# A change to a kernel

A Trainium2 kernel in raw Bass. Each change is traced through the code before it is run; then its result is given, and at the end why.

## The inputs

From the reference program:

~~~python
kernel_name = 'mk_seq_preln_d2_jaxref_r8_2b0eb3'
~~~

The reference program's inputs, by name, type and shape:

~~~text
L0_attn_x: float32 [4, 1024, 128]
L0_attn_ln1_g: float32 [128]
L0_attn_ln1_b: float32 [128]
L0_attn_Wq: float32 [128, 1024]
L0_attn_bq: float32 [1024]
L0_attn_Wk: float32 [128, 1024]
L0_attn_bk: float32 [1024]
L0_attn_Wv: float32 [128, 1024]
L0_attn_bv: float32 [1024]
L0_attn_Wg: float32 [128, 1024]
L0_attn_bg: float32 [1024]
L0_attn_decay_logit: float32 [16]
L0_attn_Wo: float32 [1024, 128]
L0_attn_bo: float32 [128]
L0_attn_ln2_g: float32 [128]
L0_attn_ln2_b: float32 [128]
L0_attn_W1: float32 [128, 512]
L0_attn_b1: float32 [512]
L0_attn_W2: float32 [512, 128]
L0_attn_b2: float32 [128]
L0_ffn_Wg: float32 [128, 16]
L0_ffn_bg: float32 [16]
L0_ffn_bias: float32 [16]
L0_ffn_W1: float32 [16, 128, 256]
L0_ffn_b1: float32 [16, 256]
L0_ffn_W2: float32 [16, 256, 128]
L0_ffn_b2: float32 [16, 128]
L1_attn_Wq: float32 [128, 128]
L1_attn_bq: float32 [128]
L1_attn_Wk: float32 [128, 128]
L1_attn_bk: float32 [128]
L1_attn_Wv: float32 [128, 128]
L1_attn_bv: float32 [128]
L1_attn_Wo: float32 [128, 128]
L1_attn_bo: float32 [128]
L1_ffn_Wq: float32 [128, 128]
L1_ffn_bq: float32 [128]
L1_ffn_Wk: float32 [128, 128]
L1_ffn_bk: float32 [128]
L1_ffn_Wv: float32 [128, 128]
L1_ffn_bv: float32 [128]
L1_ffn_Wo: float32 [128, 128]
L1_ffn_bo: float32 [128]
L1_ffn_Wg: float32 [128, 8]
L1_ffn_bg: float32 [8]
L1_ffn_W1: float32 [8, 128, 512]
L1_ffn_b1: float32 [8, 512]
L1_ffn_W2: float32 [8, 512, 128]
L1_ffn_b2: float32 [8, 128]
L1_ffn_g1: float32 [128]
L1_ffn_be1: float32 [128]
L1_ffn_g2: float32 [128]
L1_ffn_be2: float32 [128]
~~~

## The kernel

This version passes the check below. Parts that the changes do not touch are left out, as marked.

~~~python
import numpy as np
import concourse.bass as bass
from concourse import mybir
from contextlib import ExitStack, contextmanager
F32 = mybir.dt.float32
F32R = mybir.dt.float32r
U32 = mybir.dt.uint32
ALU = mybir.AluOpType
ACT = mybir.ActivationFunctionType
AX = mybir.AxisListType
B, L, D = 4, 1024, 128
P = 128
NT = L // P
HALF = 512
NH = L // HALF
TPH = HALF // P
CH = 16 * 64 // P
FF = 512 // P
HEADS, DH = 16, 8
# ... lines 20 to 28 stand in the diff
                ("ln2_g", 1), ("ln2_b", 1), ("b1", FF),
                ("att0_bq", 1), ("att0_bk", 1), ("att0_bqr", 1), ("att0_bkr", 1),
                ("att1_bq", 1), ("att1_bk", 1), ("att1_bqr", 1), ("att1_bkr", 1)):
# ... lines 32 to 36 left out
GATES = {name: i for i, name in enumerate(("moe0_bg", "moe0_bias", "moe1_bg"))}
FIRST_LOADS = 12
INV = 8
PLACES = 8
# ... lines 41 to 47 stand in the diff
@contextmanager
def stage(nc, *names):
    with ExitStack() as ctx:
        sems = [ctx.enter_context(nc.semaphore(n)) for n in names]
# ... lines 52 to 54 left out
        first = 0
        for n in range(1, len(numbers) + 1):
            if n == len(numbers) or numbers[n] != numbers[n - 1] + 1:
                nc.gpsimd.sem_clear(range(numbers[first], numbers[n - 1] + 1))
                first = n
# ... lines 60 to 62 left out
    def link(ins):
        done[0] += 1
        ins.then_inc(sem, 1)
        eng.wait_ge(sem, done[0])
    return link
NORM = ("step", "var_ready", "std_ready", "tile_ready", "turned", "y_copied")
def norm_vector(dve, t, sems, src, dst, twice=None, row_gain=None, row_shift=None):
    step, var_ready, std_ready, tile_ready = sems[:4]
    link = chain(dve, step)
    ways = 1 if twice is None else 2
    var, std, rstd, tmp = (t[k][:, 0:ways, :] for k in ("var", "std", "rstd", "tmp"))
    for i in range(NT):
        last = dve.bn_stats(t["stats"][:, i, :], src[:, i, :])
    link(last)
    for i in range(NT):
        last = dve.bn_aggr(t["mv"][:, i, :], t["stats"][:, i, :])
    link(last)
    last = dve.tensor_scalar(t["var"][:, 0, :], t["mv"][:, :, 1], EPS, None, ALU.add)
    if twice is not None:
        last = dve.tensor_scalar(t["var"][:, 1, :], t["mv"][:, :, 1], 1 + EPS, EPS * EPS, ALU.mult, ALU.add)
# ... lines 83 to 89 left out
    for way, to in ((1, twice), (0, dst)):
# ... lines 91 to 101 left out
def norm_scalar_root(act, t, sems, ways=1):
    act.wait_ge(sems[1], 1)
    act.activation(t["std"][:, 0:ways, :], t["var"][:, 0:ways, :], ACT.Sqrt).then_inc(sems[2], 1)
def norm_scalar_copy(act, t, sems, dst_t, gain=None, shift=None, bank0=0):
    turned, y_copied = sems[4:6]
# ... lines 107 to 113 left out
def norm_tensor(pe, t, sems, dst, bank0=0):
# ... lines 115 to 129 left out
    with stage(nc, *NORM, "high", "w_high") as (block, *sems, high, w_high):
        @block.sync
        def _(sp):
            sp.wait_ge(t["first_loaded"], 16 * (FIRST_LOADS - 4))
        @block.vector
        def _(dve):
            norm_vector(dve, t, sems, t["x"](), t["xn"], twice=t["yn"])
            for i in range(4):
                dve.wait_ge(w_high, i + 1)
                dve.tensor_tensor(w.low[:, i, :], t["ffh"][:, i, :], w.high[:, i, :].bitcast(F32),
                                  ALU.subtract)
            take_low_inputs(dve, t, high)
        @block.scalar
        def _(act):
            norm_scalar_root(act, t, sems, 2)
            act.wait_ge(t["weights_loaded"], 16 * 4)
            for i in range(4):
                act.activation(w.high[:, i, :], t["ffh"][:, i, :], ACT.Copy).then_inc(w_high, 1)
            norm_scalar_copy(act, t, sems, t["y_f"], t["col"]("ln1_g"), t["col"]("ln1_b"))
            split_inputs(act, t, sems, high)
        @block.tensor
        def _(pe):
            norm_tensor(pe, t, sems, t["yn"])
def recurrence(nc, t, w):
    units = [(c, h) for c in range(CH) for h in range(NH)]
    NB, LAG, BANKS = 3, 2, 6
    psum, col = t["psum"], t["col"]
# ... lines 157 to 199 left out
            norm_scalar_copy(act, t, sems, t["y_t"], col("ln2_g"), col("ln2_b"))
# ... lines 201 to 228 left out
        def _(pool):
            pool.tensor_tensor(t["x2"][:, :, :], t["xn"][:, :, :], t["row"]("bo"), ALU.add).then_inc(x_added, 1)
            for u in range(len(units)):
                pool.wait_ge(scanned, u + 1)
                pool.wait_ge(dve_used, 2 * u + 2)
                if u >= NB:
                    pool.wait_ge(out_done, u - NB + 1)
                pool.tensor_tensor(t["gated"][:, u % NB, :], t["state"][:, u % 2, :], t["qg"][:, u % 2, :],
                                   ALU.mult).then_inc(gated, 1)
def feed_forward(nc, t, w):
    psum, col = t["psum"], t["col"]
# ... lines 240 to 258 left out
        def _(act):
            norm_scalar_root(act, t, sems, 2)
            for n in range(FF * NH):
                f, h = n // NH, n % NH
                act.wait_ge(hidden, n + 1)
                act.activation(t["ffh"][:, f, h * HALF:(h + 1) * HALF], psum[:, n % 4, :], ACT.Gelu,
                               bias=col("b1", f)).then_inc(gelued, 1)
            norm_scalar_copy(act, t, sems, t["y_f"], t["col"]("ln1_g"), t["col"]("ln1_b"), 4)
            split_inputs(act, t, sems, high)
        @block.gpsimd
        def _(pool):
            link = chain(pool, x_step)
            link(pool.tensor_tensor(t["x"](), t["x"](), t["x2"][:, :, :], ALU.add))
            link(pool.tensor_tensor(t["x"](), t["x"](), t["row"]("b2"), ALU.add))
        @block.vector
        def _(dve):
            norm_vector(dve, t, sems, t["x_next"](), t["xn"], twice=t["yn"])
            take_low_inputs(dve, t, high)
            dve.wait_ge(x_step, 2)
            for h in range(NH):
                dve.wait_ge(out_done, TPH * (h + 1))
                s = slice(h * TPH, (h + 1) * TPH)
                dve.tensor_tensor(t["x"](h * TPH, TPH), psum[:, 6 + h, :].rearrange("p (a d) -> p a d", d=D),
                                  t["x"](h * TPH, TPH), ALU.add)
def pick_two(dve, link, t, layer, E, to_exp, exped):
    lg, mx, ix, sel, wt, tmp = (t[k] for k in ("lg", "mx8", "ix8", "sel", "wt", "tmp2"))
# ... lines 285 to 293 left out
        last = dve.max(mx[:, i, :], lg[:, i, :])
    link(last)
    for i in range(B * NT):
        last = dve.max_index(ix[:, i, :], mx[:, i, :], lg[:, i, :])
# ... lines 298 to 309 left out
def route(nc, t, layer, E, tiles):
    psum, T, TE = t["psum"], B * NT, B * NT * E
    lg, sel, oh0, oh1, both, pos, cnt, upto = (t[k] for k in ("lg", "sel", "oh0", "oh1", "both", "pos", "cnt", "upto"))
# ... lines 313 to 315 left out
    with stage(nc, "step", "to_exp", "exped", "both_ready", "counted") as \
            (block, step, to_exp, exped, both_ready, counted):
        @block.scalar
        def _(act):
            act.wait_ge(to_exp, 1)
            if layer:
                act.activation(lg[:, :, :], lg[:, :, :], ACT.Exp).then_inc(exped, 1)
            else:
                act.activation(t["tmp2"][:, :, 1], t["tmp2"][:, :, 0], ACT.Exp).then_inc(exped, 1)
        @block.tensor
        def _(pe):
            pe.wait_ge(both_ready, 1)
            both_flat = both[:, :, :].rearrange("p t e -> p (t e)")
            pe.matmul(psum[:, 0, 0:TE], t["before"][:, :], both_flat, start=True, stop=True)
            pe.matmul(psum[:, 1, 0:TE], t["ones"][:, :], both_flat, start=True, stop=True).then_inc(counted, 1)
        @block.vector
        def _(dve):
# ... lines 333 to 355 left out
            dve.tensor_reduce(sel[:, :, 0], oh0[:, :, :], AX.X, ALU.add)
            link(dve.tensor_reduce(sel[:, :, 1], oh1[:, :, :], AX.X, ALU.add))
            row = [1, tiles, E]
            link(dve.tensor_tensor(t["ended"][:, 0:tiles, :], iota[0:1, 0:tiles].unsqueeze(2).to_broadcast(row),
# ... lines 360 to 365 stand in the diff
    link(dve.tensor_scalar(x, x, -float(3 * 2 ** 22), None, ALU.add))
def invert(nc, t, tiles):
    psum, T = t["psum"], B * NT
    sel, hi, lo, G = t["sel"], t["hi"], t["lo"], INV
    pairs = 2 * T
    flat = lambda a: a[:, :, :].rearrange("p t k -> p (t k)")
    with stage(nc, "step", "lo_ready", "hi_ready", "used") as (block, step, lo_ready, hi_ready, used):
        @block.vector
        def _(dve):
# ... lines 375 to 378 left out
            for c in range(pairs // G):
                if c >= 2:
                    dve.wait_ge(used, G * (c - 1))
                dve.tensor_tensor(t["lo_hot"][:, c % 2, :, :], t["iota"][:, 0:P].unsqueeze(1).to_broadcast([P, G, P]),
                                  flat(lo)[:, c * G:(c + 1) * G].unsqueeze(2).to_broadcast([P, G, P]),
# ... lines 384 to 402 stand in the diff
                if n % G == 0:
                    pe.wait_ge(lo_ready, n // G + 1)
                pe.wait_ge(hi_ready, n + 1)
# ... lines 406 to 447 stand in the diff
            def up(i):
                pe.wait_ge(x_ready, i + 1)
                pe.wait_ge(staged, i + 1)
                if i >= 2:
                    pe.wait_ge(activated, F * (i - 1))
                for f in range(F):
                    last = pe.matmul(psum[:, 2 + i % 2, f * P:(f + 1) * P],
                                     t["stage"][:, i % NST, W1 + f * P:W1 + (f + 1) * P], t["x_t"][:, i % 2, :],
                                     start=True, stop=True)
                last.then_inc(hidden, 1)
            def down(i):
                pe.wait_ge(activated, F * (i + 1))
                if i >= 2:
                    pe.wait_ge(y_ready, i - 1)
                for f in range(F):
                    last = pe.matmul(psum[:, 4 + i % 2, 0:P], t["hid"][:, i % 2, f, :],
# ... lines 464 to 479 stand in the diff
                for f in range(F):
                    act.activation(t["hid"][:, i % 2, f, :], psum[:, 2 + i % 2, f * P:(f + 1) * P], func,
                                   bias=t["stage"][:, i % NST, B1 + f:B1 + f + 1]).then_inc(activated, 1)
        @block.vector
        def _(dve):
            def x_copy(i):
                dve.wait_ge(turned, i + 1)
                if i >= 2:
                    dve.wait_ge(hidden, i - 1)
                dve.tensor_copy(t["x_t"][:, i % 2, :], psum[:, i % 2, 0:P]).then_inc(x_ready, 1)
# ... lines 490 to 524 stand in the diff
    with stage(nc, *NORM, "done", "logit_step", "stored") as (block, *sems, done, logit_step, stored):
        @block.sync
        def _(sp):
            sp.wait_ge(sems[3], NT)
            sp.dma_start(t["n_rows"][bass.ds(b * L, L), :].rearrange("(i p) d -> p i d", p=P),
                         t["xn"][:, :, :]).then_inc(stored, 16)
            sp.wait_ge(stored, 16)
        if layer == 1:
            @block.gpsimd
            def _(pool):
                pool.wait_ge(sems[3], NT)
                pool.tensor_copy(t["n_view"](), t["xn"][:, :, :])
        @block.scalar
        def _(act):
            norm_scalar_root(act, t, sems)
            norm_scalar_copy(act, t, sems, t["y_t"])
        @block.tensor
        def _(pe):
            norm_tensor(pe, t, sems, t["xn"])
            for i in range(NT):
                pe.wait_ge(sems[5], i // TPH + 1)
                last = pe.matmul(t["psum"][:, 2, i * E:(i + 1) * E], t["y_t"][:, i * P:(i + 1) * P],
                                 w.gate[layer][:, 0:E], start=True, stop=True)
            last.then_inc(done, 1)
        @block.vector
        def _(dve):
            norm_vector(dve, t, sems, src, t["xn"], row_gain=row_gain, row_shift=row_shift)
            v = t["lg"][:, bass.ds(b * NT, NT), :]
            dve.wait_ge(done, 1)
            dve.tensor_tensor(v, t["psum"][:, 2, 0:NT * E].rearrange("p (t e) -> p t e", e=E),
                              t["grow"](f"moe{layer}_bg", E), ALU.add).then_inc(logit_step, 1)
            if layer == 0:
                dve.wait_ge(logit_step, 1)
# ... lines 558 to 573 stand in the diff
        @block.vector
        def _(dve):
            combine(dve, t, b, copied, mixed, lambda i, n: xn[:, i:i + n, :], t["n_view"])
            norm_vector(dve, t, sems, xn, x2, row_gain=t["row"]("g2"), row_shift=t["row"]("be2"))
            dve.wait_ge(sems[3], NT)
            for h in range(NH):
                dve.tensor_tensor(x(h * TPH, TPH), x(h * TPH, TPH), x2[:, h * TPH:(h + 1) * TPH, :],
                                  ALU.add).then_inc(added, 1)
def attention_inputs(nc, t, w, layer, a, b):
# ... lines 583 to 604 stand in the diff
            for n, (k, h) in enumerate(jobs):
                if n >= 2:
                    pe.wait_ge(rot_used, n - 1)
                pe.wait_ge(sems[5], h + 1)
                for i, m in enumerate(((wq, wqr), (wk, wkr))[k]):
                    pe.matmul(psum[:, 2 * (n % 2) + i, :], m, t["y_t"][:, h * HALF:(h + 1) * HALF],
                              start=True, stop=True).then_inc(proj_done, 1)
            for i in range(NT):
                last = pe.matmul(psum[:, 4 + i // TPH, (i % TPH) * P:(i % TPH + 1) * P], t["y_t"][:, i * P:(i + 1) * P],
# ... lines 614 to 617 left out
        def _(dve):
# ... lines 619 to 621 left out
            for n, (k, h) in enumerate(jobs):
# ... lines 623 to 628 left out
                dve.scalar_tensor_tensor(a["ra"][:, n % 2, :], psum[:, 2 * (n % 2), :], col(f"att{layer}_b{name}"),
                                         t["cos"][:, s], ALU.add, ALU.mult).then_inc(rot_a, 1)
                dve.wait_ge(proj_done, 2 * n + 2)
                dve.scalar_tensor_tensor(a["rb"][:, n % 2, :], psum[:, 2 * (n % 2) + 1, :],
                                         col(f"att{layer}_b{name}r"), t["sin"][:, s],
                                         ALU.add, ALU.mult).then_inc(rot_used, 1)
                dve.wait_ge(rot_a, n + 1)
                dve.wait_ge(rot_used, n + 1)
                dve.tensor_tensor(a["rot"][:, n % 2, :], a["ra"][:, n % 2, :], a["rb"][:, n % 2, :],
                                  ALU.add).then_inc(summed, 1)
# ... lines 639 to 645 stand in the diff
        def _(pool):
            def take_low(n):
                k, h = jobs[n]
                s = slice(h * HALF, (h + 1) * HALF)
                hi, lo = ((a["qh"], a["ql"]), (a["kh"], a["kl"]))[k]
                pool.wait_ge(high, n + 1)
                if before:
# ... lines 653 to 663 stand in the diff
            norm_scalar_copy(act, t, sems, t["y_t"], bank0=6)
            for n, (k, h) in enumerate(jobs):
                s = slice(h * HALF, (h + 1) * HALF)
                act.wait_ge(summed, n + 1)
                if before:
                    act.wait_ge(stored, before)
                act.activation((a["qh"], a["kh"])[k][:, s], a["rot"][:, n % 2, :], ACT.Copy).then_inc(high, 1)
UN = GH * NT
NKF = 4
NP = 3 * GH
S_BANK, NS = 0, 3
M_BANK, NM = 3, 2
# ... lines 676 to 681 stand in the diff
    first = [("max", *divmod(u, UN)) for u in range(LEAD)]
    first.insert(UN, ("turn_max", 0, 0))
    for u in range(LEAD, GROUPS * UN):
# ... lines 685 to 696 left out
def attention(nc, t, w, layer, a):
    psum = t["psum"]
    first, plan = fill_plan()
    fills = first + [f for at in plan for f in at]
    number = {f: n for n, f in enumerate(fills)}
    by_act = [f[0] == "turn_o" for f in fills]
    nsteps = GROUPS * STEPS
    heads = ((2, 0), (3, 1))
# ... lines 705 to 738 stand in the diff
                store_maxima(g)
                if g + 3 < GROUPS:
                    load(g + 3)
        @block.tensor
        def _(pe):
# ... lines 744 to 752 left out
            def fill(f, parts=(0, 1)):
# ... lines 754 to 761 left out
                if kind == "max":
                    i, j = place(u)
# ... lines 764 to 772 stand in the diff
                    done = number["max", g, UN - 1] + 1
                    pe.wait_ge(used, done - sum(by_act[:done]))
                    pe.transpose(psum[0:UN, bank, 0:P], a["mx"][:, g % 2, :], t["ident"][:, :]).then_inc(filled, 1)
                elif kind == "turn_out":
                    pe.wait_ge(out_copied, NH * g + u + 1)
                    for i in range(TPH):
                        last = pe.transpose(psum[:, bank, i * P:(i + 1) * P], a["o_raw"][:, u, i * P:(i + 1) * P],
                                            t["ident"][:, :])
                    last.then_inc(filled, 1)
                elif kind == "turn_o":
                    done = number["turn_out", NG * g + NG - 1, u] + 1
                    pe.wait_ge(used, done - sum(by_act[:done]))
                    for i in range(TPH):
                        last = pe.transpose(psum[:, bank, i * P:(i + 1) * P], a["o"][:, u * TPH + i, :], t["ident"][:, :])
                    last.then_inc(filled, 1)
                else:
                    pe.wait_ge(o_copied, NH * g + u + 1)
                    for i in range(TPH):
                        c = (u * TPH + i) * P
                        last = pe.matmul(psum[:, bank, i * P:(i + 1) * P], t["y_t"][:, c:c + P], w.att[layer][5],
                                         start=True, stop=True)
                    last.then_inc(filled, 1)
            def score(s, j):
                g, (h, i) = s // STEPS, divmod(s % STEPS, NT)
                n = GH * s + j
                if s % STEPS == 0 and j == 0:
# ... lines 799 to 806 stand in the diff
                b, h0 = g // NG, (g % NG) * GH
                pe.wait_ge(exped, GH * (s + 1))
# ... lines 809 to 819 stand in the diff
                two = todo.pop(0) if todo and todo[0][0] == "max" else None
                score(s, 0)
# ... lines 822 to 841 left out
        def _(act):
# ... lines 843 to 864 left out
                    copy_o(s // (NG * STEPS) - 1)
            copy_out(GROUPS - 1, NH - 1)
# ... lines 867 to 874 stand in the diff
                    continue
                dve.wait_ge(filled, n + 1)
                if kind == "max":
                    i, j = place(u)
                    c = NT * j + i
                    dve.tensor_reduce(a["mx"][:, g % 2, c:c + 1], psum[:, bank:bank + 2, :].rearrange("p a d -> p (a d)"),
                                      AX.X, ALU.max).then_inc(used, 1)
# ... lines 882 to 902 left out
def build(nc, x_in, cols_in, rows_in, gates_in, ident_in, cos_in, sin_in, w0_in, wo_in, w1_in, w2_in,
          att_in, gate_in, consts_in, moe0_in, moe1_in, out):
    with ExitStack() as ctx:
        names = {}
        def sb(name, shape, dt=F32, where=ctx):
            names[name] = names.get(name, 0) + 1
            return where.enter_context(nc.sbuf_tensor(f"{name}_{names[name]}", shape, dt))
        t = {}
        t["psum"] = ctx.enter_context(nc.psum_tensor("psum", [P, 8, HALF], F32))
# ... lines 912 to 914 left out
        t["y_t"] = sb("y_t", [P, L])
# ... lines 916 to 918 left out
        t["parts"] = nc.dram_tensor("qk_parts", [B, 2, HEADS, ROWS_QK, L], F32).ap()
# ... lines 920 to 930 left out
        att = sb("att", [P, 2, 6, P])
        w.att = [[att[:, i, k, :] for k in range(6)] for i in range(2)]
        gate_w = sb("gate_w", [P, 2, 16])
# ... lines 934 to 944 stand in the diff
        with stage(nc, "loaded") as (block, loaded):
            @block.sync
            def _(sp):
                for to, of in ((x_all[:, 0:NT, :], x_v[:, 0:NT, :]), (cols[:, :], cols_in), (t["ident"][:, :], ident_in)):
                    sp.dma_start(to, of).then_inc(loaded, 16)
                sp.wait_ge(loaded, 48)
            @block.scalar
            def _(act):
                act.wait_ge(loaded, 48)
                lo, hi = COLS["decay"]
                act.activation(t["decay"][:, :], cols[:, lo:hi], ACT.Sigmoid)
# ... lines 956 to 962 left out
        with ExitStack() as scope:
# ... lines 964 to 976 left out
            for n, (to, of) in enumerate(loads):
                nc.sync.dma_start(to, of).then_inc(t["weights_loaded" if n < 4 else "first_loaded"], 16)
            load_experts(0)
            t["x"] = view(x_all, 0)
            recurrence_start(nc, t, w)
            with nc.Fori(0, B) as b:
# ... lines 983 to 990 stand in the diff
                    t[name] = sb(name, [P, T, E], where=scope)
                for name in ("cnt", "upto", "over"):
                    t[name] = sb(name, [P, E, T], where=scope)
# ... lines 994 to 998 left out
                t["mx8"], t["ix8"] = sb("mx8", [P, T, 8], where=scope), sb("ix8", [P, T, 8], U32, where=scope)
                t["sel"], t["tmp2"] = sb("sel", [P, T, 2], where=scope), sb("tmp2", [P, T, 2], where=scope)
                t["ended"], t["who"] = sb("ended", [1, tiles, E], where=scope), sb("who", [1, tiles], where=scope)
                t["expert_of"] = sb("expert_of", [1, tiles], U32, where=scope)
# ... lines 1003 to 1014 stand in the diff
                nc.sync.dma_start(consts[:, :], consts_in).then_inc(t["moe_loaded"], 16)
                with nc.Fori(0, B) as b:
                    t["x"], t["n_view"] = view(x_all, b), view(n_all, b)
                    prepare(b)
                for eng in (nc.vector, nc.tensor, nc.gpsimd):
# ... lines 1020 to 1044 stand in the diff
                    for name in ("qh", "ql", "kh", "kl"):
# ... lines 1046 to 1067 stand in the diff
                a["mx"] = sb("mx", [P, 2, UN], where=scope)
                a["m_row"] = sb("m_row", [UN, 2, P], F32R, where=scope)
                a["rs"] = sb("rs", [P, 2, TPH, GH], where=scope)
                a["sum"] = [view(target, b) for b in range(B)]
# ... lines 1072 to 1083 stand in the diff
def layout(i):
    def cols(a):
        return np.reshape(a, (-1, P)).T
# ... lines 1087 to 1112 left out
    att = []
    for wq, wk, wv, wo in ((i["L1_attn_Wq"].T, i["L1_attn_Wk"].T, i["L1_attn_Wv"].T, i["L1_attn_Wo"].T),
                           (i["L1_ffn_Wq"], i["L1_ffn_Wk"], i["L1_ffn_Wv"], i["L1_ffn_Wo"])):
        att.append(np.stack([wq, wk, swap(wq), swap(wk), wv, wo], 1))
    gate_w = np.zeros((P, 2, 16), np.float32)
    gate_w[:, 0, :], gate_w[:, 1, 0:8] = i["L0_ffn_Wg"], i["L1_ffn_Wg"]
    consts = np.zeros((P, NCONSTS), np.float32)
# ... lines 1120 to 1128 stand in the diff
        e = w1.shape[0]
        return np.concatenate([
            w1.transpose(1, 0, 2), np.reshape(np.reshape(w2, (e, -1, P, D)).transpose(2, 0, 1, 3), (P, e, -1)),
# ... lines 1132 to 1152 left out
~~~

## The check

Each version is built for the chip and then run in the instruction-level simulator with its race detector on. The run must end, and the outputs must be finite and agree with the reference within bounds. A version can fail by a data race, a semaphore race, a deadlock, NaN or inf, wrong values, a read of memory that it has not written, or a refusal by the build. The simulator fills memory that was never written with NaN and refuses most reads of bytes that still belong to an earlier tile. The race detector takes semaphore waits and drains, with what follows from them, as order. Queue order serves between TensorE's matmuls and transposes, except in the row-tile case below; on another engine it does not order a compute instruction's write after an earlier compute instruction's read, whatever the distance. It also counts as data races, when nothing orders them, two engines on one PSUM bank and 32-partition quadrant, reads included; two matmuls from different row tiles of one tiling mode into one bank and quadrant; and two Pool instructions in which different Q7 cores both read or both write the same 16 partitions, the cores being counted from each operand's start partition. A wait on an engine's compute instruction covers its earlier compute instructions. Most reads of SBUF or PSUM bytes last written under another tensor's name are refused, padding included.

## Change 1, to the kernel above

~~~diff
--- before.py
+++ after.py
@@ -20,9 +20,12 @@
 GH = 4
 NG = HEADS // GH
 GR = GH * DH
-VW = DH + 1
-ROWS_QK = 3 * DH
+VE = DH + 1
+VW = 32
+ROWS_QK = 3 * DH + 1
 PART_STORES = 6
+KT = 32
+KM = KT // GR
 EPS = 1e-5
 COLS, at = {}, 0
 for name, n in (("ln1_g", 1), ("ln1_b", 1), ("bq", CH), ("bk", CH), ("bv", CH), ("bg", CH), ("decay", CH),
@@ -41,7 +44,7 @@
 SLOT_TILES = 80
 CONSTS, at = {}, 0
 for name, n in (("iota", P), ("iota128", B * NT), ("keep", 16 * B * NT), ("before", P), ("ones", P),
-                ("place", 2 * B * NT), ("unfilled", SLOT_TILES)):
+                ("token", B * NT)):
     CONSTS[name] = (at, at + n)
     at += n
 NCONSTS = at
@@ -360,6 +363,7 @@
                                    end[0:1, 0:E].unsqueeze(1).to_broadcast(row), ALU.is_ge))
             link(dve.tensor_reduce(t["who"][:, 0:tiles], t["ended"][:, 0:tiles, :], AX.X, ALU.add))
             dve.tensor_scalar(t["expert_of"][:, 0:tiles], t["who"][:, 0:tiles], float(E - 1), None, ALU.min)
+            dve.tensor_copy(t["slot_of"][:, :, :], sel[:, :, :])
 def floor(dve, link, x, lowest):
     link(dve.tensor_scalar(x, x, -lowest, None, ALU.add))
     link(dve.tensor_scalar(x, x, float(3 * 2 ** 22), None, ALU.add))
@@ -384,19 +388,11 @@
                                   ALU.is_equal).then_inc(lo_ready, 1)
                 for n in range(c * G, (c + 1) * G):
                     dve.tensor_scalar(t["hi_hot"][:, n % (2 * G), 0:tiles], t["iota"][:, 0:tiles],
-                                      flat(hi)[:, n:n + 1], t["place"][:, n:n + 1],
+                                      flat(hi)[:, n:n + 1], t["token"][:, n // 2:n // 2 + 1],
                                       ALU.is_equal, ALU.mult).then_inc(hi_ready, 1)
             dve.wait_ge(used, pairs)
-            v, place, token = psum[:, 2, 0:tiles], t["place_f"][:, 0:tiles], t["token_f"][:, 0:tiles]
-            link(dve.tensor_scalar(token, v, -1.0, 0.0, ALU.add, ALU.max))
-            link(dve.tensor_scalar(token, token, 0.5, None, ALU.mult))
-            floor(dve, link, token, 0.25)
-            link(dve.tensor_scalar(place, v, 0.0, None, ALU.is_equal))
-            link(dve.tensor_tensor(place, place, t["unfilled"][:, 0:tiles], ALU.mult))
-            link(dve.tensor_tensor(place, place, v, ALU.add))
-            link(dve.tensor_scalar(place, place, -1.0, None, ALU.add))
-            dve.tensor_copy(t["token_of"][:, 0:tiles], token)
-            dve.tensor_copy(t["place_of"][:, 0:tiles], place)
+            link(dve.tensor_scalar(t["token_f"][:, 0:tiles], psum[:, 2, 0:tiles], -1.0, 0.0, ALU.add, ALU.max))
+            dve.tensor_copy(t["token_of"][:, 0:tiles], t["token_f"][:, 0:tiles])
         @block.tensor
         def _(pe):
             for n in range(pairs):
@@ -406,42 +402,35 @@
                 last = pe.matmul(psum[:, 2, 0:tiles], t["lo_hot"][:, (n // G) % 2, n % G, :],
                                  t["hi_hot"][:, n % (2 * G), 0:tiles], start=(n == 0), stop=(n == pairs - 1))
                 last.then_inc(used, 1)
-def expert_tiles(nc, t, it, KT, F, func):
+def expert_tiles(nc, t, tiles, F, func):
     psum, W1, W2, B1 = t["psum"], 0, F * P, 2 * F * P
     B2 = B1 + F
     NX, NST = PLACES, 3
-    with stage(nc, "indices", "staged", "turned", "x_ready", "hidden", "activated", "y_done", "y_ready") as \
-            (block, indices, staged, turned, x_ready, hidden, activated, y_done, y_ready):
-        def moved(sems, counts, i):
-            n = i % NX
-            turns = len(range(n, KT, NX))
-            return sems[n], it * (16 * turns) + (counts[n] + 16 * (i // NX + 1))
+    with stage(nc, "staged", "turned", "x_ready", "hidden", "activated", "y_done", "y_ready",
+               *(f"stored{i}" for i in range(NX))) as \
+            (block, staged, turned, x_ready, hidden, activated, y_done, y_ready, *stored):
+        gathered, gathers = t["gathered"], list(t["gathers"])
+        for i in range(NX):
+            t["gathers"][i] += 16 * len(range(i, tiles, NX))
         @block.gpsimd
         def _(pool):
-            pool.tensor_copy(t["token_now"][:, 0:KT], t["token_of"][:, bass.ds(it * KT, KT)]).then_inc(indices, 1)
-            pool.tensor_copy(t["place_now"][:, 0:KT], t["place_of"][:, bass.ds(it * KT, KT)]).then_inc(indices, 1)
-            pool.wait_ge(indices, 2)
-            def gather(i):
+            for i in range(tiles):
                 if i >= NX:
                     pool.wait_ge(turned, i - NX + 1)
                 pool.indirect_dma_start(t["x_in"][:, i % NX, :], None, t["n_rows"],
-                                        bass.IndirectOffsetOnAxis(ap=t["token_now"][:, i:i + 1], axis=0))\
-                    .then_inc(t["gathered"][i % NX], 16)
-            for i in range(NX - 1):
-                gather(i)
-            for i in range(KT):
-                if i + NX - 1 < KT:
-                    gather(i + NX - 1)
-                pool.wait_ge(y_ready, i + 1)
-                pool.indirect_dma_start(t["answers"],
-                                        bass.IndirectOffsetOnAxis(ap=t["place_now"][:, i:i + 1], axis=0),
-                                        t["y_out"][:, i % NX, :], None).then_inc(t["scattered"][i % NX], 16)
-            for i in range(KT - NX, KT):
-                pool.wait_ge(*moved(t["scattered"], t["scatters"], i))
+                                        bass.IndirectOffsetOnAxis(ap=t["token_of"][:, i:i + 1], axis=0))\
+                    .then_inc(gathered[i % NX], 16)
+        @block.sync
+        def _(sp):
+            for i in range(tiles):
+                sp.wait_ge(y_ready, i + 1)
+                sp.dma_start(t["answers"][i * P:(i + 1) * P, :], t["y_out"][:, i % NX, :]).then_inc(stored[i % NX], 16)
+            for i in range(tiles - NX, tiles):
+                sp.wait_ge(stored[i % NX], 16 * (i // NX + 1))
         @block.tensor
         def _(pe):
             def turn(i):
-                pe.wait_ge(*moved(t["gathered"], t["gathers"], i))
+                pe.wait_ge(gathered[i % NX], gathers[i % NX] + 16 * (i // NX + 1))
                 if i >= 2:
                     pe.wait_ge(x_ready, i - 1)
                 pe.transpose(psum[:, i % 2, 0:P], t["x_in"][:, i % NX, :], t["ident"][:, :]).then_inc(turned, 1)
@@ -464,16 +453,16 @@
                                      t["stage"][:, i % NST, W2 + f * P:W2 + (f + 1) * P],
                                      start=(f == 0), stop=(f == F - 1))
                 last.then_inc(y_done, 1)
-            for i in range(KT + 2):
-                if i < KT:
+            for i in range(tiles + 2):
+                if i < tiles:
                     turn(i)
-                if 1 <= i <= KT:
+                if 1 <= i <= tiles:
                     up(i - 1)
                 if i >= 2:
                     down(i - 2)
         @block.scalar
         def _(act):
-            for i in range(KT):
+            for i in range(tiles):
                 act.wait_ge(hidden, i + 1)
                 if i >= 2:
                     act.wait_ge(y_done, i - 1)
@@ -490,35 +479,39 @@
             def y_copy(i):
                 dve.wait_ge(y_done, i + 1)
                 if i >= NX:
-                    dve.wait_ge(*moved(t["scattered"], t["scatters"], i - NX))
+                    dve.wait_ge(stored[i % NX], 16 * (i // NX))
                 dve.tensor_tensor(t["y_out"][:, i % NX, :], psum[:, 4 + i % 2, 0:P],
                                   t["stage"][:, i % NST, B2:B2 + P], ALU.add).then_inc(y_ready, 1)
             def stage_weights(i):
-                e = dve.value_load(t["expert_of"][0:1, bass.ds(it * KT + i, 1)], min_val=0, max_val=t["E"] - 1)
+                e = dve.value_load(t["expert_of"][0:1, i:i + 1], min_val=0, max_val=t["E"] - 1)
                 if i >= NST:
                     dve.wait_ge(y_ready, i - NST + 1)
                 dve.tensor_copy(t["stage"][:, i % NST, :], t["ew"][:, bass.ds(e, 1), :]
                                 .rearrange("p a c -> p (a c)")).then_inc(staged, 1)
             stage_weights(0)
-            for i in range(KT + 2):
-                if i < KT:
+            for i in range(tiles + 2):
+                if i < tiles:
                     x_copy(i)
                 if i >= 2:
                     y_copy(i - 2)
-                if i + 1 < KT:
+                if i + 1 < tiles:
                     stage_weights(i + 1)
-def fetch(sp, t, b, sem):
-    sp.dma_start(t["back"][:, :, :, :], t["answers"][bass.ds(b * (2 * L), 2 * L), :]
-                 .rearrange("(i p k) d -> p i k d", p=P, k=2)).then_inc(sem, 16)
+def fetch(pool, t, b):
+    for i in range(NT):
+        for k in range(2):
+            pool.indirect_dma_start(t["back"][:, b % 2, i, k, :], None, t["answers"],
+                                    bass.IndirectOffsetOnAxis(ap=t["slot_of"][:, b * NT + i, k:k + 1], axis=0))\
+                .then_inc(t["fetched"], 16)
+            t["fetches"] += 16
 def combine(dve, t, b, copied, mixed, out, base):
     dve.tensor_copy(t["w_now"][:, :, :], t["wt"][:, bass.ds(b * NT, NT), :]).then_inc(copied, 1)
     dve.wait_ge(copied, 1)
     for i in range(NT):
-        dve.scalar_tensor_tensor(t["mixed"][:, i, :], t["back"][:, i, 0, :], t["w_now"][:, i, 0:1],
+        dve.scalar_tensor_tensor(t["mixed"][:, i, :], t["back"][:, b % 2, i, 0, :], t["w_now"][:, i, 0:1],
                                  base(i, 1).rearrange("p a d -> p (a d)"), ALU.mult, ALU.add).then_inc(mixed, 1)
     for i in range(NT):
         dve.wait_ge(mixed, i + 1)
-        dve.scalar_tensor_tensor(out(i, 1).rearrange("p a d -> p (a d)"), t["back"][:, i, 1, :],
+        dve.scalar_tensor_tensor(out(i, 1).rearrange("p a d -> p (a d)"), t["back"][:, b % 2, i, 1, :],
                                  t["w_now"][:, i, 1:2], t["mixed"][:, i, :], ALU.mult, ALU.add).then_inc(mixed, 1)
     dve.wait_ge(mixed, 2 * NT)
 def gate_logits(nc, t, w, layer, b, E, src, row_gain=None, row_shift=None):
@@ -558,16 +551,18 @@
                 dve.tensor_tensor(v, v, t["grow"]("moe0_bias", E), ALU.add)
 def finish(nc, t, b):
     xn, x2, x = t["xn"], t["x2"], t["x"]
-    with stage(nc, *NORM, "copied", "mixed", "fetched", "added") as (block, *sems, copied, mixed, fetched, added):
+    with stage(nc, *NORM, "copied", "mixed", "added") as (block, *sems, copied, mixed, added):
         @block.sync
         def _(sp):
-            sp.wait_ge(mixed, 2 * NT)
-            fetch(sp, t, (b + 1) % B, fetched)
             for h in range(NH):
                 sp.wait_ge(added, h + 1)
-                sp.dma_start(t["out_v"][bass.ds(b, 1), :, h * TPH:(h + 1) * TPH, :], x(h * TPH, TPH))\
+                sp.dma_start(t["out_v"][b, :, h * TPH:(h + 1) * TPH, :], x(h * TPH, TPH))\
                     .then_inc(t["out_stored"], 16)
-            sp.wait_ge(fetched, 16)
+        @block.gpsimd
+        def _(pool):
+            if b + 1 < B:
+                fetch(pool, t, b + 1)
+                pool.wait_ge(t["fetched"], t["fetches"])
         @block.scalar
         def _(act):
             norm_scalar_root(act, t, sems)
@@ -583,22 +578,16 @@
     psum, col = t["psum"], t["col"]
     wq, wk, wqr, wkr, wv, wo = w.att[layer]
     jobs = [(k, h) for k in range(2) for h in range(NH)]
-    with stage(nc, *NORM, "proj_done", "rot_used", "summed", "high", "low", "v_done", "rot_a", "fetched",
-               "copied", "mixed") as \
-            (block, *sems, proj_done, rot_used, summed, high, low, v_done, rot_a, fetched, copied, mixed):
+    with stage(nc, *NORM, "proj_done", "rot_used", "summed", "high", "low", "v_done", "rot_a", "copied", "mixed") as \
+            (block, *sems, proj_done, rot_used, summed, high, low, v_done, rot_a, copied, mixed):
         stored, before = t["parts_stored"], PART_STORES * 16 * (B * layer + b)
         @block.sync
         def _(sp):
-            if layer == 0:
-                sp.wait_ge(mixed, 2 * NT)
-                fetch(sp, t, (b + 1) % B, fetched)
             for k, (first, second, third) in enumerate((("qh", "qh", "ql"), ("kh", "kl", "kh"))):
                 for i, part in enumerate((first, second, third)):
                     sp.wait_ge(low if part in ("ql", "kl") else high, NH * (k + 1))
                     sp.dma_start(t["parts"][b, k, :, i * DH:(i + 1) * DH, :],
                                  a[part][:, :].bitcast(F32)).then_inc(stored, 16)
-            if layer == 0:
-                sp.wait_ge(fetched, 16)
         @block.tensor
         def _(pe):
             norm_tensor(pe, t, sems, t["xn"], 6)
@@ -639,7 +628,8 @@
             for h in range(NH):
                 dve.wait_ge(v_done, h + 1)
                 bias = t["rows"][:, ROWS[f"att{layer}_bv"]:ROWS[f"att{layer}_bv"] + 1, :].to_broadcast([P, TPH, D])
-                dve.tensor_tensor(t["v_ext"][:, b * NT + h * TPH:b * NT + (h + 1) * TPH, :, 0:DH],
+                dve.tensor_tensor(t["v_ext"][:, b * NT + h * TPH:b * NT + (h + 1) * TPH, 0:HEADS * VE]
+                                  .rearrange("p i (h c) -> p i h c", c=VE)[:, :, :, 0:DH],
                                   psum[:, 4 + h, :].rearrange("p (i h d) -> p i h d", i=TPH, d=DH),
                                   bias.rearrange("p i (h d) -> p i h d", d=DH), ALU.add)
         @block.gpsimd
@@ -653,11 +643,18 @@
                     pool.wait_ge(stored, before)
                 pool.tensor_tensor(lo[:, s], a["rot"][:, n % 2, :], hi[:, s].bitcast(F32),
                                   ALU.subtract).then_inc(low, 1)
+            if layer == 0 and b + 1 < B:
+                fetch(pool, t, b + 1)
+            if b == B - 1:
+                pool.memset(a["qs"][:, :, :].bitcast(F32), 0.0)
+                pool.memset(a["ks"][:, :, :, :].bitcast(F32), 0.0)
             pool.wait_ge(sems[3], NT)
             pool.tensor_tensor(t["sum"](), (t["x"]() if layer == 0 else t["xn"][:, :, :]),
                                t["row"](f"att{layer}_bo"), ALU.add)
             for n in range(len(jobs)):
                 take_low(n)
+            if layer == 0 and b + 1 < B:
+                pool.wait_ge(t["fetched"], t["fetches"])
         @block.scalar
         def _(act):
             norm_scalar_root(act, t, sems)
@@ -676,6 +673,7 @@
 O_BANK = 7
 STEPS = NH * NT
 LEAD = 40
+WARM = 8
 GROUPS = B * NG
 def fill_plan():
     plan = [[] for _ in range(GROUPS * STEPS + 8)]
@@ -705,34 +703,29 @@
     units = [j for _ in range(NT) for step in range(2) for j in heads[step]]
     def place(u):
         return u // GH, units[u]
-    with stage(nc, "loaded0", "loaded1", "loaded2", "loaded3", "row0", "row1", "cleared", "filled", "used", "turned",
+    with stage(nc, "loaded0", "loaded1", "loaded2", "loaded3", "row0", "row1", "filled", "used", "turned",
                "scored", "exped", "weighed", "out_copied", "recip", "o_copied") as \
-            (block, loaded0, loaded1, loaded2, loaded3, row0, row1, cleared, filled, used, turned,
+            (block, loaded0, loaded1, loaded2, loaded3, row0, row1, filled, used, turned,
              scored, exped, weighed, out_copied, recip, o_copied):
         loaded, row = (loaded0, loaded1, loaded2, loaded3), (row0, row1)
-        PIECES = 2 * GH
-        @block.gpsimd
-        def _(pool):
-            pool.wait_ge(t["parts_stored"], PART_STORES * 16 * B * (layer + 1))
-            pool.memset(a["ks"][:, :, :].bitcast(F32), -1.0).then_inc(cleared, 1)
         @block.sync
         def _(sp):
             def load(g):
                 if g >= NKF:
                     sp.wait_ge(scored, GH * STEPS * (g - NKF + 1))
                 b, h0, n = g // NG, (g % NG) * GH, g % NKF
-                for k, to in enumerate((a["qs"], a["ks"])):
-                    for j in range(GH):
-                        sp.dma_start(to[GR * j:GR * j + ROWS_QK, n, :].bitcast(F32), t["parts"][b, k, h0 + j, :, :])\
-                            .then_inc(loaded[n], 16)
+                for j in range(GH):
+                    r = slice(GR * j, GR * j + ROWS_QK)
+                    sp.dma_start(a["qs"][r, n, :].bitcast(F32), t["parts"][b, 0, h0 + j, :, :]).then_inc(loaded[n], 16)
+                    sp.dma_start(a["ks"][r, n, j % KM, :].bitcast(F32), t["parts"][b, 1, h0 + j, :, :])\
+                        .then_inc(loaded[n], 16)
             def store_maxima(g):
                 sp.wait_ge(turned, g + 1)
                 for j in range(GH):
-                    r = GR * j + ROWS_QK
+                    r = GR * j + ROWS_QK - 1
                     sp.dma_start(a["qs"][r:r + 1, g % NKF, :].bitcast(F32).rearrange("r (i c) -> r i c", c=P),
                                  a["m_row"][NT * j:NT * (j + 1), g % 2, :].bitcast(F32)).then_inc(row[g % 2], 16)
             sp.wait_ge(t["parts_stored"], PART_STORES * 16 * B * (layer + 1))
-            sp.wait_ge(cleared, 1)
             for g in range(3):
                 load(g)
             for g in range(GROUPS):
@@ -764,9 +757,9 @@
                     if u == 0 and parts[0] == 0:
                         pe.wait_ge(loaded[g % NKF], 16 * 2 * GH * (g // NKF + 1))
                     for h in parts:
-                        r = slice(GR * j, GR * j + ROWS_QK)
+                        r = slice(j // KM * KT, (j // KM + 1) * KT)
                         last = pe.matmul(psum[:, bank + h, :], a["qs"][r, g % NKF, i * P:(i + 1) * P],
-                                         a["ks"][r, g % NKF, h * HALF:(h + 1) * HALF], start=True, stop=True)
+                                         a["ks"][r, g % NKF, j % KM, h * HALF:(h + 1) * HALF], start=True, stop=True)
                     if parts[-1] == 1:
                         last.then_inc(filled, 1)
                 elif kind == "turn_max":
@@ -799,8 +792,8 @@
                     pe.wait_ge(row[g % 2], 16 * GH * (g // 2 + 1))
                 if n >= NS:
                     pe.wait_ge(exped, n - NS + 1)
-                r = slice(GR * j, GR * j + ROWS_QK + 1)
-                pe.matmul(psum[:, S_BANK + n % NS, :], a["ks"][r, g % NKF, i * P:(i + 1) * P],
+                r = slice(j // KM * KT, (j // KM + 1) * KT)
+                pe.matmul(psum[:, S_BANK + n % NS, :], a["ks"][r, g % NKF, j % KM, i * P:(i + 1) * P],
                           a["qs"][r, g % NKF, h * HALF:(h + 1) * HALF], start=True, stop=True).then_inc(scored, 1)
             def weigh(s):
                 g, (h, i) = s // STEPS, divmod(s % STEPS, NT)
@@ -809,11 +802,13 @@
                 if i == 0 and (g or h):
                     pe.wait_ge(out_copied, NH * g + h)
                 for j in range(GH):
-                    last = pe.matmul(psum[GR * j:GR * j + VW, O_BANK, :], t["v_ext"][:, b * NT + i, h0 + j, :],
+                    last = pe.matmul(psum[GR * j:GR * j + VW, O_BANK, :], t["v_ext"][:, b * NT + i, VE * (h0 + j):VE * (h0 + j) + VW],
                                      a["p"][:, (GH * s + j) % NP, :], start=(i == 0), stop=(i == NT - 1))
                 last.then_inc(weighed, 1)
-            for f in first:
+            for n, f in enumerate(first):
                 fill(f)
+                if n >= len(first) - WARM:
+                    pe.matmul(psum[:, S_BANK, 0:HALF // 2], w.att[layer][5], t["y_t"][:, 0:HALF // 2], start=True, stop=True)
             for s in range(nsteps):
                 todo = list(plan[s])
                 one = todo.pop(0) if todo and todo[0][0] == "max" else None
@@ -867,8 +862,7 @@
             copy_o(B - 1)
         @block.vector
         def _(dve):
-            dve.memset(psum[:, O_BANK, :], 0.0).then_inc(recip, 1)
-            recips = 1
+            recips = 0
             for n, (kind, g, u) in enumerate(fills):
                 bank = M_BANK + 2 * (n % NM)
                 if kind == "turn_o":
@@ -934,11 +928,12 @@
         w.gate = [gate_w[:, i, :] for i in range(2)]
         t["wt"], t["w_now"] = sb("wt", [P, B * NT, 2]), sb("w_now", [P, NT, 2])
         t["n_rows"] = nc.dram_tensor("n_rows", [B * L, D], F32).ap()
-        t["answers"] = nc.dram_tensor("answers", [2 * B * L + SLOT_TILES * P, D], F32).ap()
+        t["answers"] = nc.dram_tensor("answers", [SLOT_TILES * P, D], F32).ap()
+        t["slot_of"] = sb("slot_of", [P, B * NT, 2], U32)
         t["parts_stored"], t["out_stored"] = (ctx.enter_context(nc.semaphore(n)) for n in ("parts_stored", "out_stored"))
-        t["gathered"], t["scattered"] = ([ctx.enter_context(nc.semaphore(f"{n}{i}")) for i in range(PLACES)]
-                                         for n in ("gathered", "scattered"))
-        t["gathers"], t["scatters"] = [0] * PLACES, [0] * PLACES
+        t["gathered"] = [ctx.enter_context(nc.semaphore(f"gathered{i}")) for i in range(PLACES)]
+        t["gathers"] = [0] * PLACES
+        t["fetched"], t["fetches"] = ctx.enter_context(nc.semaphore("fetched")), 0
         def view(tiles, b):
             return lambda i=0, n=NT: tiles[:, bass.ds(b * NT + i, n), :]
         x_v = x_in.rearrange("b (i p) d -> p (b i) d", p=P)
@@ -983,8 +978,8 @@
                 t["x"], t["x_next"] = view(x_all, b), view(x_all, (b + 1) % B)
                 recurrence(nc, t, w)
                 feed_forward(nc, t, w)
-        def mixture(layer, E, F, func, rounds, KT, prepare):
-            W, tiles, T = 2 * F * P + F + D, rounds * KT, B * NT
+        def mixture(layer, E, F, func, tiles, prepare):
+            W, T = 2 * F * P + F + D, B * NT
             with ExitStack() as scope:
                 t["E"] = E
                 for name in ("lg", "oh0", "oh1", "both", "pos"):
@@ -1003,12 +998,8 @@
                 t["stage"] = sb("stage", [P, 3, W], where=scope)
                 t["hi"], t["lo"] = sb("hi", [P, T, 2], where=scope), sb("lo", [P, T, 2], where=scope)
                 t["lo_hot"], t["hi_hot"] = sb("lo_hot", [P, 2, INV, P], where=scope), sb("hi_hot", [P, 2 * INV, tiles], where=scope)
-                for name in ("place_f", "token_f"):
-                    t[name] = sb(name, [P, tiles], where=scope)
-                for name in ("place_of", "token_of"):
-                    t[name] = sb(name, [P, tiles], U32, where=scope)
-                for name in ("place_now", "token_now"):
-                    t[name] = sb(name, [P, KT], U32, where=scope)
+                t["token_f"] = sb("token_f", [P, tiles], where=scope)
+                t["token_of"] = sb("token_of", [P, tiles], U32, where=scope)
                 for name in ("x_in", "y_out"):
                     t[name] = sb(name, [P, PLACES, D], where=scope)
                 t["x_t"], t["hid"] = sb("x_t", [P, 2, P], where=scope), sb("hid", [P, 2, F, P], where=scope)
@@ -1020,25 +1011,23 @@
                     eng.wait_ge(t["moe_loaded"], 32 * (layer + 1))
                 route(nc, t, layer, E, tiles)
                 invert(nc, t, tiles)
-                with nc.Fori(0, rounds) as it:
-                    expert_tiles(nc, t, it, KT, F, func)
-                for n in range(PLACES):
-                    for counts in (t["gathers"], t["scatters"]):
-                        counts[n] += 16 * rounds * len(range(n, KT, PLACES))
+                expert_tiles(nc, t, tiles, F, func)
         def fetch_first(scope):
-            t["back"] = sb("back", [P, NT, 2, D], where=scope)
+            t["back"] = sb("back", [P, 2, NT, 2, D], where=scope)
             t["mixed"] = sb("mixed", [P, NT, D], where=scope)
-            with stage(nc, "fetched") as (block, fetched):
-                @block.sync
-                def _(sp):
-                    fetch(sp, t, 0, fetched)
-                    sp.wait_ge(fetched, 16)
-        mixture(0, 16, 2, ACT.Relu, 4, 20, lambda b: gate_logits(nc, t, w, 0, b, 16, t["x"]()))
+            with stage(nc) as (block,):
+                @block.gpsimd
+                def _(pool):
+                    fetch(pool, t, 0)
+                    pool.wait_ge(t["fetched"], t["fetches"])
+        mixture(0, 16, 2, ACT.Relu, 80, lambda b: gate_logits(nc, t, w, 0, b, 16, t["x"]()))
         experts.close()
         for layer in range(2):
             with ExitStack() as scope:
                 a = {}
-                t["v_ext"] = sb("v_ext", [P, B * NT, HEADS, VW], where=scope)
+                t["v_ext"] = sb("v_ext", [P, B * NT, HEADS * VE + VW - VE], where=scope)
+                a["qs"] = sb("qs", [P, NKF, L], F32R, where=scope)
+                a["ks"] = sb("ks", [P, NKF, KM, L], F32R, where=scope)
                 target = (x_all, n_all)[layer]
                 with ExitStack() as inner:
                     t["cos"], t["sin"] = sb("cos", [P, L], where=inner), sb("sin", [P, L], where=inner)
@@ -1046,22 +1035,32 @@
                         a[name] = sb(name, [P, L], F32R, where=inner)
                     for name in ("ra", "rb", "rot"):
                         a[name] = sb(name, [P, 2, HALF], where=inner)
-                    with stage(nc, "loaded") as (block, loaded):
+                    with stage(nc, "loaded", "row_set", "rows_stored") as (block, loaded, row_set, rows_stored):
                         @block.sync
                         def _(sp):
                             sp.dma_start(t["cos"][:, :], cos_in).then_inc(loaded, 16)
                             sp.dma_start(t["sin"][:, :], sin_in).then_inc(loaded, 16)
+                            if layer == 0:
+                                sp.wait_ge(row_set, 2)
+                                for b in range(B):
+                                    for k, name in enumerate(("ra", "rb")):
+                                        sp.dma_start(t["parts"][b, k, :, ROWS_QK - 1, :].rearrange("h (a c) -> h a c", a=2),
+                                                     a[name][0:HEADS, :, :]).then_inc(rows_stored, 16)
+                                sp.wait_ge(rows_stored, 16 * 2 * B)
                             sp.wait_ge(loaded, 32)
+                        if layer == 0:
+                            @block.vector
+                            def _(dve):
+                                dve.memset(a["ra"][0:HEADS, :, :], 0.0).then_inc(row_set, 1)
+                                dve.memset(a["rb"][0:HEADS, :, :], -1.0).then_inc(row_set, 1)
                         @block.gpsimd
                         def _(pool):
-                            pool.memset(t["v_ext"][:, :, :, DH:VW], 1.0)
+                            pool.memset(t["v_ext"][:, :, :], 1.0)
                     if layer == 0:
                         fetch_first(inner)
                     for b in range(B):
                         t["x"], t["sum"] = view(x_all, b), view(target, b)
                         attention_inputs(nc, t, w, layer, a, b)
-                a["qs"] = sb("qs", [P, NKF, L], F32R, where=scope)
-                a["ks"] = sb("ks", [P, NKF, L], F32R, where=scope)
                 a["p"] = sb("p", [P, NP, HALF], where=scope)
                 a["o_raw"] = sb("o_raw", [P, NH, HALF], where=scope)
                 a["o"] = t["x2"]
@@ -1072,12 +1071,12 @@
                 attention(nc, t, w, layer, a)
         room_for_experts(8, 4)
         load_experts(1)
-        mixture(1, 8, 4, ACT.Gelu, 3, 24,
+        mixture(1, 8, 4, ACT.Gelu, 72,
                 lambda b: gate_logits(nc, t, w, 1, b, 8, t["n_view"](), t["row"]("g1"), t["row"]("be1")))
         experts.close()
         with ExitStack() as scope:
             fetch_first(scope)
-            with nc.Fori(0, B) as b:
+            for b in range(B):
                 t["x"], t["n_view"] = view(x_all, b), view(n_all, b)
                 finish(nc, t, b)
             nc.sync.wait_ge(t["out_stored"], 16 * NH * B)
@@ -1120,9 +1119,7 @@
     for name, value in (("iota", np.arange(P)), ("iota128", P * np.arange(B * NT)),
                         ("keep", np.arange(16 * B * NT) % (B * NT) != 0), ("before", r[:, None] < r[None, :]),
                         ("ones", np.ones(P)),
-                        ("place", 1 + (2 * P * np.arange(B * NT)[:, None] + 2 * r[:, None, None]
-                                       + np.arange(2)).reshape(P, -1)),
-                        ("unfilled", 1 + 2 * B * L + P * np.arange(SLOT_TILES) + r[:, None])):
+                        ("token", 1 + P * np.arange(B * NT) + r[:, None])):
         consts[:, CONSTS[name][0]:CONSTS[name][1]] = value
     def expert_weights(name):
         w1, w2, b1, b2 = (i[name + n] for n in ("W1", "W2", "b1", "b2"))
~~~

### Trace

1. Hunks in order.
- Constants: VE=9, VW=32, ROWS_QK=25, KT=32, KM=32//32=1; `token` replaces `place` and `unfilled`.
- `route`: new U32 `slot_of`. `invert`: token only.
- `expert_tiles`: unrolled, gathers on Pool, plain stores on SP, semaphores `stored0..7`.
- `fetch`: indirect gathers on Pool into a two-way `back`; `combine`, `finish` and `attention_inputs` follow.
- `v_ext` packed to 167 columns; memsets of `qs`/`ks` at b=3.
- `attention`: `cleared` and the O_BANK memset gone, K=32 operands, warm-up matmuls into bank 0.
- Allocation: `qs`/`ks` before `inner`; parts row 24 filled through `ra`/`rb`; Python loop around `finish`.

2. Slot numbering. Flat entry n belongs to token tile n//2 and choice n%2. The constant is 1 + 128*t + p, matching `t["token"][:, n // 2:n // 2 + 1]`. The matmul puts it at partition lo, column hi. An empty slot gives 0, then max(-1, 0)=0, a valid row. Largest value 4096 is exact in fp32. The two pointer scalars are both fp32. Tile i stores row i*128+p, so the answer for a slot lies at 128*hi+lo. `slot_of` copies `sel` after the linked final reductions. The lines splitting `sel` into hi and lo are left out, but the old inversion used the same slot. Capacity: 8192/128=64 tiles plus one partial per expert gives 80 and 72. This agrees with both calls and with the 80-tile `answers`.

3. Expert pipeline. Gather i=8 waits `turned` 1, so place 0 has been read. PE waits gathered[0] >= 0+16 for i=0, 32 for i=8, and 160 for i=72. Layer 1 begins at base 160 since `t["gathers"]` gained 16*10; the list was copied before the addition. Can two gathers share a semaphore in flight? Gather 8 needs transpose 0, which waited for gather 0's full 16, so no. Output: y_copy(8) waits stored[0] >= 16, y_copy(79) waits stored[7] >= 144, the ninth store. SP ends with 160 on all eight; for 72 tiles, 144. Every store has landed before later fetches.

4. PE/ACT/DVE loop. At i=0, turn(0) needs the gather and x_copy(0) needs `turned` 1; stage_weights(0) precedes. At i=40 the staging for 41 waits `y_ready` 39, supplied by y_copy(38) earlier on DVE, whose down(38) is issued at PE trip 40. No cycle. The last trips 80 and 81 only drain `down` and `y_copy`. One doubt is the 80 unrolled `value_load` calls, against 20 and 24 before: do registers run out? The printed lines do not show how a builder recycles them; this remains a build risk, not a finding.

5. Fetch. Each b adds 16 gathers, 256 counts, and the wait is for the total, so sharing `fetched` is harmless. In the block for b, combine reads `back[:, b % 2]` while the gathers write the other half. The wait stands before the Pool body ends, and the next block reads it. `slot_of` and `answers` change in layer 1 only after all layer 0 fetches have been waited for. With b=3 nothing is fetched. `stage(nc)` with no names: the printed clear loop is range(1, 1), empty.

6. Row 24. Could max logits be polluted by the new row? SP stores zero rows from `ra` and -1 rows from `rb` to parts row 24 after `row_set` 2, and waits 128. Part stores touch rows 0..23 only, so layer 1 still finds row 24. Loads bring qs row 24 = 0 and ks row 24 = -1, adding zero to max products. Rows 25..31 come from Pool memsets under names `qs` and `ks`, in a block finished before the loads. The scores then use -1 times the stored maximum, as before.

7. New overlap: load(g) and store_maxima(g) both write row 32j+24. PE waits all 128 counts of `loaded[0]` before the first max of group 0; turn_max waits for all its maxima; `turned` follows, and SP waits for it. That chain orders the two DMAs and the max reads before the overwrite. Reload of the slot at g=4 waits `scored` 64, and those scores waited `row`. Closed.

8. Value product. Head 15 reads columns 135..166, within 167. The memset covers every column, then eight-column writes follow. Each matmul writes 32 partitions at 32j, so all four quadrants of bank 7 are written and the removed memset leaves no gap. Extra rows are finite mixtures. `recips = 0` matches the removed increment; the consuming lines are left out. The changed output view has three free dims (i stride 167, h stride 9, c), which fits the 3-D patterns the Trainium skill ("DVE: scalar operands, raw-bit mode, write accounting and state across instructions") gives for tensor_tensor.

9. Warm-up. Eight fp32 matmuls write bank 0, columns 0..255, while fills use banks 3..6. Their operands `w.att` and `y_t` are written already. Does score 0 into bank 0 conflict? The warm-up has K=128 and score 0 K=32 at row 0, so they are not different row tiles of one tiling mode; both run on TensorE, and PSUM writes land in issue order per the Trainium skill ("PSUM — Partial Sum Buffer"). ACT reads bank 0 only after `scored`, and score 0 uses start=True. A later write of `y_t` follows the PE-filled output chain.

10. Space. Layer scope with `inner`: v_ext 21376, qs and ks 32768, cos/sin 8192, high/low parts 16384, ra/rb/rot 12288, back 16384, mixed 4096: 111488 bytes. The permanent total is partly left out, but visible pieces (two 16 KiB tensors, several of 4 KiB, weights) suggest under 90 KiB, against about 208 KiB.

11. `finish`: `out_v[b, ...]` drops the leading dim and matches [P, 4, D]; `out_stored` ends at 128 as waited for.

12. Forecast: no certain fault. The riskiest access is the second write of qs row 24, closed by `sp.wait_ge(turned, g + 1)` behind the loaded and max waits. The residual risks are register use of the unrolled loads and the warm-up's row-tile treatment.

Verdict before the run: it passes the check (chance of passing: 77 in 100).

### Result

The version passed the check. It also gave the right result on a Trainium2 chip.

## Why change 1 passed

A near version read memory that it had not written, or went out of bounds:

~~~text
RuntimeError: Attempt to read data for sbuf tensor kh_1 (id: 79) accessed memory that's potentially conflicting with
  - ks_1 (line 908, 
~~~

From that version to this one:

~~~diff
--- before.py
+++ after.py
@@ -646,4 +646,7 @@
             if layer == 0 and b + 1 < B:
                 fetch(pool, t, b + 1)
+            if b == B - 1:
+                pool.memset(a["qs"][:, :, :].bitcast(F32), 0.0)
+                pool.memset(a["ks"][:, :, :, :].bitcast(F32), 0.0)
             pool.wait_ge(sems[3], NT)
             pool.tensor_tensor(t["sum"](), (t["x"]() if layer == 0 else t["xn"][:, :, :]),
@@ -701,15 +704,9 @@
     def place(u):
         return u // GH, units[u]
-    with stage(nc, "loaded0", "loaded1", "loaded2", "loaded3", "row0", "row1", "cleared", "filled", "used", "turned",
+    with stage(nc, "loaded0", "loaded1", "loaded2", "loaded3", "row0", "row1", "filled", "used", "turned",
                "scored", "exped", "weighed", "out_copied", "recip", "o_copied") as \
-            (block, loaded0, loaded1, loaded2, loaded3, row0, row1, cleared, filled, used, turned,
+            (block, loaded0, loaded1, loaded2, loaded3, row0, row1, filled, used, turned,
              scored, exped, weighed, out_copied, recip, o_copied):
         loaded, row = (loaded0, loaded1, loaded2, loaded3), (row0, row1)
-        PIECES = 2 * GH
-        @block.gpsimd
-        def _(pool):
-            for n in range(NKF):
-                pool.memset(a["qs"][:, n, :].bitcast(F32), 0.0).then_inc(cleared, 1)
-                pool.memset(a["ks"][:, n, :, :].bitcast(F32), 0.0).then_inc(cleared, 1)
         @block.sync
         def _(sp):
@@ -717,6 +714,4 @@
                 if g >= NKF:
                     sp.wait_ge(scored, GH * STEPS * (g - NKF + 1))
-                else:
-                    sp.wait_ge(cleared, 2 * (g + 1))
                 b, h0, n = g // NG, (g % NG) * GH, g % NKF
                 for j in range(GH):
@@ -1032,4 +1027,6 @@
                 a = {}
                 t["v_ext"] = sb("v_ext", [P, B * NT, HEADS * VE + VW - VE], where=scope)
+                a["qs"] = sb("qs", [P, NKF, L], F32R, where=scope)
+                a["ks"] = sb("ks", [P, NKF, KM, L], F32R, where=scope)
                 target = (x_all, n_all)[layer]
                 with ExitStack() as inner:
@@ -1065,6 +1062,4 @@
                         t["x"], t["sum"] = view(x_all, b), view(target, b)
                         attention_inputs(nc, t, w, layer, a, b)
-                a["qs"] = sb("qs", [P, NKF, L], F32R, where=scope)
-                a["ks"] = sb("ks", [P, NKF, KM, L], F32R, where=scope)
                 a["p"] = sb("p", [P, NP, HALF], where=scope)
                 a["o_raw"] = sb("o_raw", [P, NH, HALF], where=scope)
~~~

The place most easily broken is the clearing of `qs` and `ks`. The SP part stores of the last `attention_inputs` read `kh`, `kl`, `qh` and `ql`, and that SP body ends without waiting for `stored`.

The near version allocated `ks` after `inner` had closed, so its bytes could be those of `kh`. Its Pool body in `attention` cleared them with no wait on `parts_stored`. The message names that pair, a read of `kh_1` conflicting with `ks_1`. The reader is likely a part store of `kh`, which the message does not state. In the kernel before the change, `pool.wait_ge(t["parts_stored"], PART_STORES * 16 * B * (layer + 1))` stood before the `ks` memset.

The passing version drops that Pool wait but allocates `a["qs"]` and `a["ks"]` in `scope` before `inner` opens. They stay live beside `kh`, so the memsets at `b == B - 1` cannot touch its bytes, whatever stores are in flight. SP still waits for `parts_stored` before the first load.

The rule comes from the message and the check: bytes reused under a new name need every earlier reader ordered first. The skill's DMA page supports the hazard: only the full completion count shows that a DMA is done.

The trace in hindsight. The forecast was right, but the deciding risk was not closed. Step 6 places the memsets before the loads and never asks whether they share bytes with `kh` under its pending stores; step 10 uses the new allocation only for a space sum. Step 12's riskiest access, qs row 24, is ordered but is not the near fault.

Step 4 is false: "The last trips 80 and 81 only drain `down` and `y_copy`"; PE trip 80 also runs `up(79)`, since `1 <= i <= tiles` holds.

Steps 2, 8, 9 and 10 lean partly on left-out lines; step 10's permanent total is an estimate. The pass settles the register doubt of step 4, and the simulator and chip runs both accepted the warm-up matmuls of step 9.

To carry over. When a change removes a semaphore wait ahead of a clear, or moves the clear, check whether the cleared tensor reuses bytes of a closed scope whose DMA reads may still be in flight. Either separate allocation or a wait for their full count covers it.
